# Deferring four FFN heads of batches 4 and 5 into the last round, moving the layernorm root product to the vector engine, and retiming around both

A Trainium2 kernel in raw Bass, reviewed for correctness before it was run.

## The reference

~~~python
import numpy as np
import jax
import jax.numpy as jnp
def _softmax(x, axis=-1):
    return jax.nn.softmax(x, axis=axis)
def _gelu(x):
    return jax.nn.gelu(x, approximate=True)
def _silu(x):
    return jax.nn.silu(x)
def _sigmoid(x):
    return jax.nn.sigmoid(x)
def _layernorm(x, axis=-1, eps=1e-05):
    m = jnp.mean(x, axis=axis, keepdims=True)
    v = jnp.var(x, axis=axis, keepdims=True)
    return (x - m) / jnp.sqrt(v + eps)
def _scatter_add(tgt, idx, src, axis=0):
    return tgt.at[idx].add(src)
def _segment_sum(src, seg, n):
    return jax.ops.segment_sum(src, seg, n)
kernel_name = 'mk_xattn_ffn_d1_seqx_r2_4e2d91'
def setup_inputs(seed: int=0):
    np.random.seed(seed)
    _w = jnp.asarray
    def _rec_inputs():
        import jax
        import jax.numpy as jnp
        _rk = jax.random.key(seed)
        x = -0.000125 + 0.9999 * jax.random.normal(jax.random.fold_in(_rk, 1), (8, 512, 2048), jnp.float32)
        _lenS = 512 - jax.random.randint(jax.random.fold_in(_rk, 7), (8,), 0, max(1, 512 // 4) + 1, jnp.int32)
        _lenS2 = 512 - jax.random.randint(jax.random.fold_in(_rk, 8), (8,), 0, max(1, 512 // 4) + 1, jnp.int32)
        _ctx_4096P = jax.random.normal(jax.random.fold_in(_rk, 11), (8, 16, 2048), jnp.float32)
        _ctx_4096c = jax.random.dirichlet(jax.random.fold_in(_rk, 511), 0.3 * jnp.ones((16,), jnp.float32), (8, 512))
        _ctx_4096t = jnp.einsum('bsk,bkd->bsd', _ctx_4096c, _ctx_4096P)
        _ctx_4096t = _ctx_4096t * jax.lax.rsqrt(jnp.mean(jnp.square(_ctx_4096t)) + 1e-12) * 0.953939
        ctx_4096 = -1.52775e-05 + 0.999936 * (_ctx_4096t + 0.3 * jax.random.normal(jax.random.fold_in(_rk, 611), (8, 512, 2048), jnp.float32))
        return (x, ctx_4096)
    x, ctx_4096 = _rec_inputs()
    def _L0_xattn_setup():
        import jax, jax.numpy as jnp
        import numpy as np
        B, C, D = (8, 512, 2048)
        GROUPS = 8
        ATTN_SCALE = 1.0
        RESID = 1.0
        EPS = 1e-05
        key = jax.random.key(seed)
        ks = jax.random.split(key, 9)
        s = 1.0 / np.sqrt(C)
        return {'inp_q': jax.random.normal(ks[0], (B, C, D), jnp.float32), 'inp_k': jax.random.normal(ks[1], (B, C, D), jnp.float32), 'inp_v': jax.random.normal(ks[2], (B, C, D), jnp.float32), 'Wt': jax.random.normal(ks[3], (C, C), jnp.float32) * s, 'Wp': jax.random.normal(ks[4], (C, C), jnp.float32) * s, 'Wg': jax.random.normal(ks[5], (C, C), jnp.float32) * s, 'Wz': jax.random.normal(ks[6], (C, C // GROUPS), jnp.float32) * s, 'gn_w': jax.random.normal(ks[7], (C,), jnp.float32), 'gn_b': jax.random.normal(ks[8], (C,), jnp.float32)}
    _L0_xattn_all = _L0_xattn_setup()
    _L0_xattn_in = {k: v for k, v in _L0_xattn_all.items() if k in ('Wt', 'Wp', 'Wg', 'Wz', 'gn_w', 'gn_b')}
    del _L0_xattn_all
    def _L0_ffn_setup():
        import jax, jax.numpy as jnp
        import numpy as np
        B, L, H, Dh, M = (4, 1024, 16, 128, 512)
        D = H * Dh
        key = jax.random.key(seed)
        kx, ku, kd, kp = jax.random.split(key, 4)
        x = jax.random.normal(kx, (B, L, D), dtype=jnp.float32)
        up = jax.random.normal(ku, (H, Dh, M), dtype=jnp.float32)
        down = jax.random.normal(kd, (H, M, Dh), dtype=jnp.float32)
        perm = jax.random.permutation(kp, D)
        return {'x': x, 'up': up, 'down': down, 'perm': perm}
    _L0_ffn_all = _L0_ffn_setup()
    _L0_ffn_in = {k: v for k, v in _L0_ffn_all.items() if k in ('up', 'down', 'perm')}
    del _L0_ffn_all
    return {'x': x, 'ctx_4096': ctx_4096, 'L0_xattn_Wt': _L0_xattn_in['Wt'], 'L0_xattn_Wp': _L0_xattn_in['Wp'], 'L0_xattn_Wg': _L0_xattn_in['Wg'], 'L0_xattn_Wz': _L0_xattn_in['Wz'], 'L0_xattn_gn_w': _L0_xattn_in['gn_w'], 'L0_xattn_gn_b': _L0_xattn_in['gn_b'], 'L0_ffn_up': _L0_ffn_in['up'], 'L0_ffn_down': _L0_ffn_in['down'], 'L0_ffn_perm': _L0_ffn_in['perm']}
def reference(x, ctx_4096, L0_xattn_Wt, L0_xattn_Wp, L0_xattn_Wg, L0_xattn_Wz, L0_xattn_gn_w, L0_xattn_gn_b, L0_ffn_up, L0_ffn_down, L0_ffn_perm):
    import jax
    import jax.numpy as jnp
    def _L0_xattn_ref(inp_q, inp_k, inp_v, Wt, Wp, Wg, Wz, gn_w, gn_b):
        import jax, jax.numpy as jnp
        import numpy as np
        B, C, D = (8, 512, 2048)
        GROUPS = 8
        ATTN_SCALE = 1.0
        RESID = 1.0
        EPS = 1e-05
        residual = inp_v * RESID
        t = jnp.einsum('oc,bcd->bod', Wt, inp_v)
        p = jnp.einsum('oc,bcd->bod', Wp, inp_q)
        g = jnp.einsum('oc,bcd->bod', Wg, inp_k)
        b, c, d = t.shape
        cg = c // GROUPS
        tg = t.reshape(b, GROUPS, cg * d)
        pg = p.reshape(b, GROUPS, cg * d)
        gg = g.reshape(b, GROUPS, cg * d)
        att = jnp.sum(pg * gg, axis=-1, keepdims=True) * ATTN_SCALE
        x = (att * tg).reshape(b, c, d)
        xg = x.reshape(b, GROUPS, cg, d)
        Wzg = Wz.reshape(GROUPS, cg, cg)
        y = jnp.einsum('goi,bgid->bgod', Wzg, xg).reshape(b, c, d)
        yg = y.reshape(b, GROUPS, cg * d)
        mu = jnp.mean(yg, axis=-1, keepdims=True)
        var = jnp.var(yg, axis=-1, keepdims=True)
        yn = ((yg - mu) * jax.lax.rsqrt(var + EPS)).reshape(b, c, d)
        return yn * gn_w[None, :, None] + gn_b[None, :, None] + residual
    def _L0_ffn_ref(x, up, down, perm):
        import jax, jax.numpy as jnp
        import numpy as np
        B, L, H, Dh, M = (4, 1024, 16, 128, 512)
        D = H * Dh
        b, l, Dm = x.shape
        h, d = (up.shape[0], up.shape[1])
        unperm = jnp.argsort(perm)
        t = x.reshape(b * l, Dm)
        t = t[:, perm]
        t = t.reshape(b * l, h, d)
        t = jnp.einsum('bhd,hdm->bhm', t, up)
        t = jax.nn.gelu(t, approximate=False)
        t = jnp.einsum('bhm,hmd->bhd', t, down)
        t = t.reshape(b * l, h * d)
        t = t[:, unperm]
        out = t.reshape(b, l, Dm)
        return out
    x = x + _L0_xattn_ref(_layernorm(x, axis=-1), ctx_4096, ctx_4096, L0_xattn_Wt, L0_xattn_Wp, L0_xattn_Wg, L0_xattn_Wz, L0_xattn_gn_w, L0_xattn_gn_b)
    x = x + _L0_ffn_ref(_layernorm(x, axis=-1), L0_ffn_up, L0_ffn_down, L0_ffn_perm)
    return x
_drawn_inputs = setup_inputs
def setup_inputs(seed=0):
    import zlib
    import numpy as np
    out = dict(_drawn_inputs(seed))
    spreads = {}
    factors = {'L0_xattn_gn_b': 8.0}
    for name, (base, spread) in spreads.items():
        noise = np.random.default_rng([zlib.crc32(name.encode()), seed]).standard_normal(out[name].shape)
        drawn = base * np.exp(spread * noise) if base else spread * noise
        out[name] = jnp.asarray(drawn.astype(out[name].dtype))
    for name, factor in factors.items():
        out[name] = (out[name] * factor).astype(out[name].dtype)
    return out
~~~

## The kernel before

This version passed the check below.

Parts that the change does not touch are left out, as marked.

~~~python
from collections import Counter, defaultdict
from contextlib import ExitStack
import concourse.bass as bass
from concourse import mybir
F32 = mybir.dt.float32
F32R = mybir.dt.float32r
I32 = mybir.dt.int32
U32 = mybir.dt.uint32
ALU = mybir.AluOpType
ACT = mybir.ActivationFunctionType
AXIS = mybir.AxisListType
B = 8
C = 512
D = 2048
P = 128
NT = C // P
W = 512
NQ = D // W
ND = D // P
NM = 4
EPS = 1e-5
NRAW = 3
NFB = 6
TURN = [(15.9, 19.0, 22.3, 25.5)] + [(13.5, 17.7, 22.8, 30.65)] + [(13.5, 17.7, 22.2, 27.8)] + [(13.5, 18.8, 22.6, 27.8)] * 4
SBT = 5
CJ = 4
UPS = (0, 2, 3)
LOCAL = 3
STAGE = {(0, 0): (0, 1), (0, 1): (2, 3), (1, 0): (4, 5), (1, 1): (0, 1)}
S_EARLY = ([(-1 + 0.2 * dt, 0.5 + 0.2 * dt) for dt in range(4)],
           [(2.0, 2.5), (2.25, 2.75), (3.0, 3.25), (3.5, 3.75)])
S_LOAD = (-13, -10, -7, -2.8, -1, 3.2, 4.8, 6.8)
YHEADS = {1: (8, 9), 2: (4, 5, 6, 7)}
S_FIRST = ((-5.9, -4.9, -3.9, -2.9), (-9.9, -7.9, -5.9, -3.9))
S_LATE = {4: 2.55, 5: 2.8, 6: 3.3, 7: 4.4}
def units(i):
    if i == 0:
        return []
    if i == 1:
        return [(h, [0]) for h in range(8, 16)]
    half = [8 * (i % 2) + h for h in range(8)]
    if i == 2:
        half = half[6:] + half[:6]
    ws = [(h, [i - 2, i - 1]) for h in half]
    if i == B - 1:
        rest = [8 * ((i + 1) % 2) + h for h in range(8)]
        ws = ws[:1] + [(h, [i - 1]) for h in rest] + ws[1:] + [(h, [i]) for h in range(ND)]
    return ws
def blocks(i):
    return NT - 2 if i > LOCAL else NT - 1 if i == LOCAL else NT
def sums(i):
    return range(2 if i == LOCAL else 0, 4)
class Counts:
    def __init__(self):
        self.n = Counter()
        self.at = {}
    def up(self, signal, *key, sem=None, by=1):
        sem = sem or signal
        assert (signal, *key) not in self.at, (signal, key)
        self.n[sem] += by
        self.at[(signal, *key)] = (sem, self.n[sem])
        return (sem, self.n[sem])
    def dma(self, signal, *key, sem=None, count=1):
        return self.up(signal, *key, sem=sem, by=16 * count)
def plan():
# ... lines 66 to 98 left out
    def s_hi(i, dt):
        free["shi", i, dt] = take(s_half(i, dt))
        slot["half", i, dt] = s_half(i, dt)[1:]
        give(n.up("shi", i, dt), ("raw", slot["s", i, dt // 2]))
        order.append(("s_hi", i, dt))
# ... lines 104 to 170 left out
    def s_fix(i, c1):
# ... lines 172 to 174 left out
        order.append(("s_fix", i, c1))
    def s_evh(i, c1):
        if c1 == 0:
            free["sev", i] = take(("R", 0, 0), ("R", 0, 1))
        t = n.up("sevh", i, c1)
        give(t, ("PP", c1 // 2, c1 % 2))
        order.append(("s_evh", i, c1))
    def s_evl(i, c1):
        t = n.up("sevl", i, c1)
        give(t, ("PP", c1 // 2, c1 % 2))
# ... lines 185 to 197 left out
    def bn_y(i, q, ot):
        n.up("bny", i, q, ot)
        order.append(("bn_y", i, q, ot))
    def aggr_y(i):
        free["mvy", i] = take(("mvy",))
        for ot in range(NT + 1):
# ... lines 204 to 227 left out
    def v_mm(i, ot):
# ... lines 229 to 234 left out
        order.append(("v_mm", i, ot))
    def v_att(i, ot):
        if ot == 0:
            free["att", i] = take(("att",))
# ... lines 239 to 272 left out
    def load_m(i, j):
# ... lines 274 to 276 left out
        order.append(("load_m", i, j))
    def s_dot(i, c1, g):
        if (c1, g) == (0, sums(i)[0]):
            free["dot", i] = take(("dot",))
        t = n.up("dot", i, c1, g)
        if g == sums(i)[-1]:
            give(t, ("PP", c1 // 2, c1 % 2))
            if c1 == NT - 1 or m_tile(i, c1) != m_tile(i, c1 + 1):
                give(t, ("raw", slot["m", i, m_tile(i, c1)]))
        order.append(("s_dot", i, c1, g))
    def dot_sum(i):
        free["half", i] = take(("half",))
        for g in sums(i):
            t = n.up("dsum", i, g)
# ... lines 291 to 294 left out
    def g_mean_mm(i):
        free["gm", i] = take(("PP", *g_bank(i)))
        give(n.up("gmm", i, 0), ("att",), *([("half",)] if i >= LOCAL else []))
        order.append(("g_mean_mm", i))
    def g_mean(i):
# ... lines 300 to 319 left out
    def mean_x1(i):
# ... lines 321 to 324 left out
        order.append(("mean_x1", i))
    def x1_piece(i, ct, hf):
        t = n.up("x1", i, ct, hf)
        give(t, ("X", ct))
        if (ct, hf) == (NT - 1, 1):
            give(t, ("A",))
        order.append(("x1_piece", i, ct, hf))
    def square_x1(i, ct, hf):
        k = 2 * ct + hf
        if k == 0:
            free["sq", i] = take(("sq",))
        if i < B - 1:
            free["sqj", i, k] = take(*banks(2 + k % 2))
        t = n.up("sq", i, ct, hf)
        if i < B - 1:
            give(t, *banks(2 + k % 2))
        order.append(("square_x1", i, ct, hf))
    def sum_sq(i):
        free["vr", i] = take(("vr",))
        give(n.up("vr", i), ("sq",))
        order.append(("sum_sq", i))
    def root_x1(i):
        free["sd", i] = take(("sd",))
        for k in range(3):
            t = n.up("rs2", i, k)
            if k == 0:
                give(t, ("vr",))
        order.append(("root_x1", i))
    def shift_x1(i):
        free["nm2", i] = take(("nm2",))
        n.up("nm2", i)
        t = n.up("mb", i)
        give(t, ("bc",), ("nm1",))
        order.append(("shift_x1", i))
    def store_sd(i):
        give(n.dma("vq", i, count=4), ("rowd",))
        order.append(("store_sd", i))
    def turn_sd(i):
        free["rowd", i] = take(("rowd",))
        give(n.up("tsd", i), ("sd",))
        order.append(("turn_sd", i))
    def spread_sd(i):
        free["sm", i] = take(("SM", i % 2))
        n.dma("sdmb", i, sem=f"sdmb{i % 2}")
        order.append(("spread_sd", i))
    def xln2(i, ct, half=None):
        t = n.up("xln2", i, ct) if half is None else n.up("xln2", i, ct, half)
        if ct == NT - 1 and half != 0:
            give(t, ("nm2",))
        order.append(("xln2", i, ct, half))
    def turn(i, q, ct):
        if ct == 0:
# ... lines 377 to 422 left out
    def g_hi(f, b):
        free["ghi", f] = take(("G", f % 2))
        n.up("ghi", f)
        order.append(("g_hi", f, b))
    def g_lo(f, b):
        n.up("glo", f)
        order.append(("g_lo", f, b))
    def resid(f, b):
        n.up("rmul", f)
        give(n.up("radd", f), ("SM", b % 2))
        order.append(("resid", f, b))
    def up_mm(f, p, k, w):
        slot["up", f, p] = k
        free["up", f, p] = take(*banks(k))
# ... lines 437 to 440 left out
        order.append(("up_mm", f, p, w))
    def gelu(f, p, kk, i):
        s = kk % 3
        buf = ("HX",) if s == 2 else ("R", parts(i)[0], s)
# ... lines 445 to 465 left out
    def constants():
        n.up("half", 0)
        n.up("half", 1)
        for k in range(4):
            n.up("avg", k)
        n.up("zero", 0)
        n.up("zero", 1)
        n.up("bd0")
        order.append(("constants",))
# ... lines 475 to 510 left out
    put(5.3, load_wp)
    put(8.0, wp_hi)
    put(8.1, wp_lo)
    put(21.5, keep_wp)
    put(9.5, fold_mm)
    for pr in range(2):
        put(10.5 + 0.1 * pr, fold_hi, pr)
        put(10.7 + 0.1 * pr, fold_lo, pr)
    for k, h in enumerate((10, 11, 12, 13, 14, 15, 0, 1, 2, 3)):
        t = 17 + 1.8 * k
        put(t, load_raw, h)
        put(t + 3.3, w_hi, h)
        put(t + 3.4, w_lo, h)
        put(t + 3.5, keep_w, h)
    base = [0, 36, 88, 156] + [223 + 66 * k for k in range(B - 4)]
    f = 0
    w = 0
    w_used = {}
    kept = []
    for i in range(B):
        s0 = base[i]
        nb = blocks(i)
        local = i >= LOCAL
        y0, v0, f0 = s0 + 16, s0 + 32, s0 + 32 + nb
        first = i == 0
        late = 1.0 if i == 1 else 0
        for k, h in enumerate(YHEADS.get(i, ())):
            put(y0 + (3.6, 5.6)[k // 2] + late, load_raw, h)
            put(y0 + 8.0 + 1.8 * k + late, w_hi, h)
            put(y0 + 8.1 + 1.8 * k + late, w_lo, h)
            put(y0 + 8.2 + 1.8 * k + late if k < len(YHEADS[i]) - 2 else f0 - 2.5, keep_w, h)
        for j in range(8):
            put(s0 + (-9 if (i, j) == (2, 2) else S_LOAD[j] if i > 1 else (-14, -10, -8)[j] if i and j < 3 else 2 * j - (5 if i or j else 10)), load_s, i, j)
        for dt in range(ND):
            t = s0 + (dt - 2.6 if i < 2 else S_FIRST[i > 2][dt] if dt < 4 else S_LATE.get(dt, dt - 2.6))
            put(t, s_hi, i, dt)
# ... lines 547 to 551 left out
        for q in range(NQ):
            for ct in range(NT):
                t = s0 + 6 + 2.1 * ct + 0.4 * q + (1.9 if ct == 3 else 0)
                t = 10.4 + 1.4 * ct + 0.22 * q if first else s0 + 11 + 2.1 * ct + 0.5 * q if i == 1 else t
                put(t, bn_x, i, ct, q)
        if first:
            for ct in range(NT):
                put(5.4 + 1.7 * ct, load_x, i, ct)
        put(y0 + 2.2 + late, aggr_x, i)
        put(y0 + (2.3 + late if i else 8), root_x, i)
        for q, t in enumerate((s0 + 9, s0 + 11, s0 + 13, y0 + 1.5 + late)):
            put(t, load_c, i, q)
        put(s0 + 12.6 if i > LOCAL else y0 + (12.4 if 0 < i < 3 else 4.2), load_wg, i)
        for q, t in enumerate((y0 - 3, y0 + 0.4, y0 + 4.3, y0 + 8.3)):
            put(t, y_hi, i, q)
            put(y0 + 9.15 if i > LOCAL and q == 3 else t + 0.2, y_lo, i, q)
        for q, t in enumerate((y0 - 1, y0 + 1.2, y0 + 2.6, y0 + 4.6)):
            for ct in range(NT):
                put(t + 0.25 * ct + late, row_c, i, q, ct)
                put(y0 - 1.5 + 2.4 * q + 0.5 * ct + 2 * late, add_c, i, q, ct)
        put(y0 + 5.8 + late, sum_c, i)
        put(y0 + 5.9 + late, store_sum, i)
        put(y0 + (7.1 if local else 7.6 + late), spread_sum, i)
        for c1 in range(NT):
            put(y0 + 10.0 + 0.55 * c1 if local else y0 + 11.3 + (0.6 if i < 2 else 0) + 0.6 * c1, s_fix, i, c1)
            put(y0 + 10.25 + 0.55 * c1 if local else y0 + 11.5 + (0.6 if i < 2 else 0) + 0.6 * c1, s_evh, i, c1)
            put(y0 + 10.9 + 0.55 * c1 if local else y0 + 12.2 + (0.6 if i < 2 else 0) + 0.6 * c1, s_evl, i, c1)
            for g in sums(i) if local else ():
                put(y0 + ((13.0, 14.2, 15.3, 16.6) if i == LOCAL else (12.7, 14.2, 15.7, 17.15))[c1] + 0.1 * g, s_dot, i, c1, g)
        if local:
            put(y0 + (17.2 if i == LOCAL else 17.7), dot_sum, i)
            for j, t in enumerate((6.2, 9.0) if i == LOCAL else (4.4, 6.2, 9.3, 13.2)):
                put(y0 + t, load_m, i, j)
        if i == LOCAL:
            put(f0 + 4, keep_wg)
        if i in (LOCAL, LOCAL + 1):
            r = i - LOCAL
            put(s0 + 1.2, load_ab, r)
            put(s0 + 4.0, ab_hi, r)
            put(s0 + 4.3, ab_lo, r)
            for e in range(2):
                put(s0 + 8.85 + 1.2 * e, m_mm, r, e)
                for pr in range(2):
                    t = s0 + 9.25 + 1.2 * (e + pr * e) + 0.05 * pr
                    put(t, m_ev, r, e, pr)
                    put(t + 0.4, store_m, r, e, pr)
        for q in range(NQ):
            for ot in range(NT):
                put(y0 + 4 * q + ot, y_mm, i, q, ot)
            for pr in range(2):
                t = y0 + 4 * q + 2 * pr + (3 if (i, q, pr) == (2, 3, 0) else 2)
                put(t, y_ev, i, q, pr)
                for e in range(2):
                    put(t + 0.6 + 0.5 * e, bn_y, i, q, 2 * pr + e)
        if i:
            put(s0 + 12.5 if i > LOCAL else y0 + 1, load_wph, i)
            put(y0 + 12.1, load_wpl, i)
        for ot in range(nb):
            put(v0 + ot + (0.5 if i and ot == nb - 1 else 0), v_mm, i, ot)
            put(v0 + ot + ((1.4 if i else 0.5) if ot == nb - 1 else 0.95), v_att, i, ot)
        put(v0 + nb - 0.6, aggr_y, i)
        later = 0 < i < B - 1
        gs0 = f0 + (3.9 if later else 0)
        put(gs0 + 1.2, g_mean_mm, i)
        put(gs0 + 1.25, g_mean, i)
        put(gs0 + (2.5 if later else 2.3), g_var_mm, i)
        put(gs0 + (2.55 if later else 2.35), g_var_a, i)
        put(gs0 + (2.6 if later else 2.4), g_root, i)
        put(gs0 + (3.9 if first or later else 5.25), g_var_b, i)
        last = i == B - 1
        for k in range(8):
            ct, hf = k // 2, k % 2
            t = f0 + 5 + 0.8 * k if first else f0 + 3.25 + 2 * (k + 2) if last else base[i + 1] - 0.3 + 0.95 * k
            put(t, x1_piece, i, ct, hf)
            put(t + (1.2 if last else 0.9), square_x1, i, ct, hf)
            if hf and not last:
                put(t + 0.1, load_x, i + 1, ct)
        put(gs0 + (4.1 if first or later else 5.26), mean_x1, i)
        e = f0 + 12 if first else f0 + 22.8 if last else base[i + 1] + 8.6
        put(e, sum_sq, i)
        put(e + 0.1, root_x1, i)
        put(e + 0.9, shift_x1, i)
        put(e + 1.8, turn_sd, i)
        put(e + 1.9, store_sd, i)
        put(f0 + 43 if last else f0 + 29.5 if i == 0 else e + 5, spread_sd, i)
        for ct in range(NT):
            for half in range(2 if last else 0):
                put(e + 1.1 + 1.5 * (4 * half + ct), xln2, i, ct, half)
            if not last:
                put(e + 1.1 + (0.6 if first else 0.9) * ct, xln2, i, ct)
        for q in range(NQ):
            t = base[i + 1] + TURN[i][q] if not last else e + (6.2, 8.9, 12.1, 14.7)[q]
            for ct in range(NT):
                put(t + (0.6 if last else 0.08 if (i, q) == (1, 3) else 0.25) * ct, turn, i, q, ct)
            put(t + 3 if last else base[i + 1] + (32 if i == 1 else 28.8 if i >= LOCAL - 1 else 28.3) if q == NQ - 1 else t + 1.3, store_x, i, q)
        ws = units(i)
        gs = [(b, h, x) for x, (h, bs) in enumerate(ws) for b in bs]
        if 1 < i < B - 1:
            gs[1], gs[2] = gs[2], gs[1]
        end = len(gs)
        for g, (b, h, x) in enumerate(gs):
            lead = f0 + 2 * g
            tg = max(lead - 6.5, v0 - 1)
            if i == 1 and g < 3:
                tg = v0 - 3.6 + 0.1 * g
            elif g == 0:
                tg = y0 + 7.9 if i == 2 else v0 - 3
            elif 1 < i < B - 1 and g == 1:
                tg = y0 + 13.3 if i == 2 else v0 - 2.2
            put(tg, gather, f, b, h, (g + (4 if i > 1 else 0)) % NFB)
            put(lead - (2.45 if g else 3.9 if i == 2 else 3.0), g_hi, f, b)
            put(lead - (2.1 if g else 3.7 if i == 2 else 1.7 if i > LOCAL else 2.8), g_lo, f, b)
            put(lead - 2.05, resid, f, b)
            for p in range(2):
                kk = 2 * g + p
                left = 2 * end - kk
                tu = f0 + (kk - 1 if kk else -1)
                td = f0 + kk + 1.5
                if left < 3:
                    td = f0 + 2 * end + (-0.5 * left if last else (1.5, 0)[left - 1])
                put(tu, up_mm, f, p, UPS[(kk - 2 * end) % 3], w + x)
                put(tu + 0.6, gelu, f, p, kk, i)
                put(tu + 1.2, h_lo, f, p)
                put(td, dn_mm, f, p, w + x)
                w_used[w + x] = (tu + 0.55, td + 0.55)
            put(td + 0.45, add_r, f)
            put(td + 0.6, scatter, f, b, h)
            f += 1
        for x, (h, bs) in enumerate(ws):
            for j in range(2):
                if x < 2 and i < 3:
                    kept.append((w + x, j, h))
                    continue
                if w + x in (2, 3):
                    t = f0 + 0.1 + 0.02 * (2 * x + j)
                else:
                    t = w_used[{4: 0, 5: 1, 6: 4, 7: 5}.get(w + x, w + x - 2)][j]
                t = max(t, (s0 + 2 if i > LOCAL else y0 + 7) + 2 * x) if x < 2 else t
                put(t, load_w, w + x, h, j)
        w += len(ws)
    for t, _, stage, a in sorted(tasks, key=lambda t: t[:2]):
        stage(*a)
# ... lines 694 to 706 left out
def build_in(nc, ctx, x, cx, xT, cT, Wt, WpT, Wg, WpS, WgS, WzT, gnw, gnb, up, down, perm, outs):
    def sb(name, shape, dt=F32):
        return ctx.enter_context(nc.sbuf_tensor(name, shape, dt))
# ... lines 710 to 712 left out
    S = {name: ctx.enter_context(nc.semaphore("s_" + name)) for name in total}
    PP = [ctx.enter_context(nc.psum_tensor(f"PP{k}", [P, 2, 512], F32)) for k in range(4)]
    X = sb("X", [P, NT, D])
    Z = sb("Z", [P, NT, D])
    R = [sb(f"R{k}", [P, 8, 512], F32R) for k in range(3)]
    HX = sb("HX", [P, 4, 512], F32R)
    RAW = [sb(f"RAW{k}", [P, 4, 512]) for k in range(NRAW)]
    WC = sb("WC", [P, 2, NT, C], F32R)
    WW = [sb(f"WW{k}", [P, 4, 512], F32R) for k in range(2)]
    GG = sb("GG", [P, 4, 512], F32R)
    G = [GG[:, 2 * k:2 * k + 2, :] for k in range(2)]
    FB = sb("FB", [P, NFB, 512])
    SMM = sb("SMM", [P, 4, 512])
    SM = [SMM[:, 2 * k:2 * k + 2, :].rearrange("p a n -> p (a n)").rearrange("p (r k c) -> p k r c", r=4, k=2)
# ... lines 727 to 731 left out
    ag = sb("ag", [P, 4])
    perm_sb = sb("perm_sb", [P, ND], I32)
    gw = sb("gw", [P, NT])
    gb = sb("gb", [P, NT])
    half = sb("half", [P, 2, NT])
    bn1 = sb("bn1", [P, NT, NQ * 6])
    bny = sb("bny", [P, NT, NQ * 6])
# ... lines 739 to 758 left out
    xg_d = [nc.dram_tensor(f"xg_scratch{b}", [D, C], F32, kind="Internal") for b in range(B)]
    w_d = nc.dram_tensor("w_scratch", [ND, P, 4, 512], F32, kind="Internal")
    m_d = nc.dram_tensor("m_scratch", [NT, P, 4, C], F32, kind="Internal")
    wg_d = nc.dram_tensor("wg_scratch", [P, 4, 256], F32, kind="Internal")
    wp_d = nc.dram_tensor("wp_scratch", [P, 8, 512], F32, kind="Internal")
    vs_d = nc.dram_tensor("vs_scratch", [B, C], F32, kind="Internal")
    vq_d = nc.dram_tensor("vq_scratch", [B, 4, 2, P], F32, kind="Internal")
# ... lines 766 to 810 left out
    def tensor(eng):
        pe = Passed(eng, S)
        for stage, *a in order:
# ... lines 814 to 830 left out
            elif stage == "s_mm":
# ... lines 832 to 835 left out
                eng.matmul(s_bank(c1), hi[:, 0, part(c1)], lo[:, 1, :], start=False,
                           stop=(dt == ND - 1)).then_inc(S["smm"], 1)
            elif stage == "y_mm":
                i, q, ot = a
# ... lines 840 to 930 left out
    def scalar(eng):
        act = Passed(eng, S)
        for stage, *a in order:
# ... lines 934 to 981 left out
            elif stage == "s_evh":
# ... lines 983 to 988 left out
                eng.activation(R[0][:, c1, :], s_bank(c1), ACT.Identity,
                               scale=rs[:, 0, c1:c1 + 1]).then_inc(S["sevh"], 1)
            elif stage == "square_x1":
                i, ct, hf = a
                k = 2 * ct + hf
                cs = slice(hf * 1024, (hf + 1) * 1024)
                act.wait_ge(*at["nm1", i, 1])
                act.wait_ge(*at["x1", i, ct, hf])
                if k == 0:
                    for t in free["sq", i]:
# ... lines 999 to 1005 left out
                eng.activation(junk, Z[:, ct, cs], ACT.Square, bias=nm1[:, 1, ct:ct + 1], scale=1.0,
                               accum_out=sq[:, ct, hf:hf + 1]).then_inc(S["sq"], 1)
            elif stage == "xln2":
                i, ct, half = a
                cs = slice(0, D) if half is None else slice(half * 1024, (half + 1) * 1024)
                act.wait_ge(*at["rs2", i, 1])
                act.wait_ge(*at["nm2", i])
                act.wait_ge(*at["x1", i, ct, 1])
                eng.activation(Z[:, ct, cs], Z[:, ct, cs], ACT.Identity, bias=nm2[:, ct:ct + 1],
                               scale=rs[:, 1, ct:ct + 1]).then_inc(S["xln2"], 1)
            elif stage == "g_hi":
                f, b = a
# ... lines 1018 to 1029 left out
    def vector(eng):
        dve = Passed(eng, S)
        for stage, *a in order:
            if stage == "constants":
                eng.memset(half[:, 0, :], -0.5).then_inc(S["half"], 1)
                eng.memset(half[:, 1, :], 0.5).then_inc(S["half"], 1)
                eng.memset(avg[:], 0.0).then_inc(S["avg"], 1)
                dve.wait_ge(*at["avg", 0])
                eng.memset(avg[0:64, 0:64], 1.0 / 64).then_inc(S["avg"], 1)
                eng.memset(avg[64:128, 64:128], 1.0 / 64).then_inc(S["avg"], 1)
                eng.memset(every[:], 1.0 / 64).then_inc(S["avg"], 1)
                eng.memset(colc[:], 0.0).then_inc(S["zero"], 1)
                eng.memset(cold[:], 0.0).then_inc(S["zero"], 1)
                eng.memset(Z[:, 0, 1024:1536], 0.0).then_inc(S["bd0"], 1)
            elif stage == "ab_lo":
# ... lines 1045 to 1062 left out
            elif stage == "dot_sum":
# ... lines 1064 to 1068 left out
                for g in sums(i):
                    eng.tensor_tensor_reduce(out=dotj[:, g, :], in0=dot[:, g, :], in1=rs[:, 0, :], scale=1.0, scalar=0.0,
                                             op0=ALU.mult, op1=ALU.add, accum_out=ag[:, g:g + 1]).then_inc(S["dsum"], 1)
            elif stage == "fold_lo":
                pr = a[0]
# ... lines 1074 to 1080 left out
            elif stage == "aggr_x":
# ... lines 1082 to 1088 left out
                for t in free["nmu", i]:
                    dve.wait_ge(*t)
                eng.tensor_scalar(nmu[:], mv1[:, :, 0], -1.0, None, ALU.mult).then_inc(S["nmu"], 1)
            elif stage == "s_lo":
                i, dt = a
# ... lines 1094 to 1108 left out
            elif stage == "sum_c":
# ... lines 1110 to 1112 left out
                for t in free["scol", i]:
                    dve.wait_ge(*t)
                dve.wait_ge(*at["zero", 0])
                if i:
                    dve.wait_ge(*at["sst", i - 1, "total"])
# ... lines 1118 to 1122 left out
                eng.scalar_tensor_tensor(out=scol[:], in0=mv1[:, :, 0], scalar=float(D), in1=colc[:, 0:NT],
                                         op0=ALU.mult, op1=ALU.add).then_inc(S["sst"], 1)
            elif stage == "s_fix":
                i, c1 = a
                dve.wait_ge(*at["smm", i, ND - 1, c1])
                dve.wait_ge(*at["sb", i])
                dve.wait_ge(*at["nmu", i])
# ... lines 1130 to 1165 left out
            elif stage == "g_mean":
# ... lines 1167 to 1176 left out
                dve.wait_ge(*at["gst", i, "diff"])
                eng.tensor_tensor(sm[:, 1, :], sm[:, 0, :], sm[:, 0, :], ALU.mult).then_inc(gst, 1)
                dve.wait_ge(*at["gst", i, "square"])
                eng.tensor_tensor(sm[:, 2, :], sm[:, 1, :], mvy[:, :, 1], ALU.add).then_inc(gst, 1)
                if i >= LOCAL:
                    dve.wait_ge(*at["gst", i, "high"])
                eng.tensor_scalar(sm[:, 3, :], gm[:, 0, :], 64.0, None, ALU.mult).then_inc(gst, 1)
            elif stage == "g_var_a":
                i = a[0]
                gst = S["gst"]
                dve.wait_ge(*at["gmm", i, 1])
                dve.wait_ge(*at["gst", i, "att"])
                eng.tensor_tensor(sm[:, 4, :], g_bank(i)[:, 8:12], sm[:, 3, :], ALU.mult).then_inc(gst, 1)
                dve.wait_ge(*at["gst", i, "va"])
                eng.tensor_tensor(sm[:, 4, :], sm[:, 4, :], sm[:, 3, :], ALU.mult).then_inc(gst, 1)
            elif stage == "g_var_b":
                i = a[0]
                gst = S["gst"]
                dve.wait_ge(*at["gpw", i, 1])
                eng.tensor_tensor(sm[:, 0, :], rs[:, 2, :], sm[:, 3, :], ALU.mult).then_inc(gst, 1)
                dve.wait_ge(*at["gst", i, "r"])
                dve.wait_ge(*at["gw",])
                for t in free["A", i]:
                    dve.wait_ge(*t)
                eng.tensor_tensor(sm[:, 5, :], sm[:, 0, :], gw[:], ALU.mult).then_inc(gst, 1)
                dve.wait_ge(*at["gst", i, "A"])
                eng.tensor_tensor(sm[:, 1, :], gm[:, 1, :], sm[:, 5, :], ALU.mult).then_inc(gst, 1)
                dve.wait_ge(*at["gst", i, "mA"])
                dve.wait_ge(*at["gb",])
# ... lines 1206 to 1208 left out
            elif stage == "mean_x1":
                i = a[0]
                dve.wait_ge(*at["gst", i, "A"])
                for t in free["nm1", i]:
                    dve.wait_ge(*t)
                eng.tensor_tensor(nm1[:, 0, :], sm[:, 5, :], mvy[:, :, 0], ALU.mult).then_inc(S["nm1"], 1)
                dve.wait_ge(*at["nm1", i, 0])
                eng.scalar_tensor_tensor(out=nm1[:, 1, :], in0=scol[:], scalar=-1.0 / D, in1=nm1[:, 0, :],
                                         op0=ALU.mult, op1=ALU.subtract).then_inc(S["nm1"], 1)
            elif stage == "x1_piece":
                i, ct, hf = a
                cs = slice(hf * 1024, (hf + 1) * 1024)
                dve.wait_ge(*at["gst", i, "A"])
                dve.wait_ge(*at["yev", i, NQ - 1, ct // 2])
                dve.wait_ge(*at["xc", i, NQ - 1, ct])
                eng.scalar_tensor_tensor(out=Z[:, ct, cs], in0=Z[:, ct, cs], scalar=sm[:, 5, ct:ct + 1],
                                         in1=X[:, ct, cs], op0=ALU.mult, op1=ALU.add).then_inc(S["x1"], 1)
            elif stage == "sum_sq":
                i = a[0]
                dve.wait_ge(*at["sq", i, NT - 1, 1])
                for t in free["vr", i]:
                    dve.wait_ge(*t)
                eng.tensor_reduce(vr[:], sq[:], AXIS.X, ALU.add).then_inc(S["vr"], 1)
            elif stage == "shift_x1":
                i = a[0]
                dve.wait_ge(*at["rs2", i, 1])
                dve.wait_ge(*at["nm1", i, 1])
                for t in free["nm2", i]:
                    dve.wait_ge(*t)
                eng.tensor_tensor(nm2[:], nm1[:, 1, :], rs[:, 1, :], ALU.mult).then_inc(S["nm2"], 1)
                dve.wait_ge(*at["zero", 1])
                if i:
                    dve.wait_ge(*at["tsd", i - 1])
                dve.wait_ge(*at["gst", i, "bc"])
                eng.tensor_tensor(sd[:, 1, :], bc[:], nm1[:, 1, :], ALU.subtract).then_inc(S["mb"], 1)
            elif stage == "turn_sd":
                i = a[0]
                dve.wait_ge(*at["rs2", i, 2])
                dve.wait_ge(*at["mb", i])
                for t in free["rowd", i]:
                    dve.wait_ge(*t)
                eng.transpose(rowd[:], cold[:]).then_inc(S["tsd"], 1)
            elif stage == "turn":
                i, q, ct = a
                dve.wait_ge(*(at["xln2", i, ct] if i < B - 1 else at["xln2", i, ct, q // 2]))
                if ct == 0:
                    for t in free["tb", i, q]:
                        dve.wait_ge(*t)
                eng.transpose(tb_tile(i, q)[:, :, ct, :],
                              Z[:, ct, cols(q)].rearrange("p (b j) -> p b j", j=32)).then_inc(S["tr"], 1)
            elif stage == "g_lo":
                f, b = a
                dve.wait_ge(*at["ghi", f])
# ... lines 1262 to 1274 left out
    def gpsimd(eng):
        pool = Passed(eng, S)
        for stage, *a in order:
            if stage == "wp_lo":
                pool.wait_ge(*at["wph",])
                eng.tensor_tensor(GG[:], RAW[slot["wp"]][:], f32(HX[:]), ALU.subtract).then_inc(S["wpl"], 1)
            elif stage == "load_raw":
                h = a[0]
                for t in free["rw", h]:
                    pool.wait_ge(*t)
                eng.dma_start(raw_tile(h)[:, 0, :], up[h]).then_inc(S[slot["rw", h][1]], 16)
                eng.dma_start(raw_tile(h)[:, 1, :].rearrange("p (t d) -> p t d", t=NM),
                              down[h].rearrange("(t p) d -> p t d", p=P)).then_inc(S[slot["rw", h][1]], 16)
            elif stage == "w_hi":
                h = a[0]
                if h == 11:
                    pool.wait_ge(*at["slo", 0, ND - 1])
                pool.wait_ge(*at["rw", h])
                for t in free["wsp", h]:
                    pool.wait_ge(*t)
                eng.tensor_copy(WW[h % 2][:, 0:4:2, :], raw_tile(h)).then_inc(S["whi"], 1)
            elif stage == "w_lo":
                h = a[0]
                k = h % 2
                pool.wait_ge(*at["whi", h])
                eng.tensor_tensor(WW[k][:, 1:4:2, :], raw_tile(h), f32(WW[k][:, 0:4:2, :]),
                                  ALU.subtract).then_inc(S["wlo"], 1)
            elif stage == "keep_w":
                h = a[0]
                pool.wait_ge(*at["wlo", h])
                eng.dma_start(w_d[h], f32(WW[h % 2][:])).then_inc(S[f"wk{h % 2}"], 16)
            elif stage == "root_x":
                i = a[0]
                pool.wait_ge(*at["mv1", i, NT - 1])
                eng.tensor_scalar(ve[:, 0, :], mv1[:, :, 1], EPS, None, ALU.add).then_inc(S["ve1"], 1)
                pool.wait_ge(*at["ve1", i])
                pool.wait_ge(*at["half", 1])
                for t in free["rs1", i]:
                    pool.wait_ge(*t)
                eng.tensor_tensor(rs[:, 0, :], ve[:, 0, :], half[:, 0, :], ALU.pow).then_inc(S["rs1"], 1)
            elif stage == "root_x1":
                i = a[0]
                pool.wait_ge(*at["vr", i])
                eng.tensor_scalar(ve[:, 1, :], vr[:], 1.0 / D, EPS, ALU.mult, ALU.add).then_inc(S["rs2"], 1)
                pool.wait_ge(*at["rs2", i, 0])
                if i:
                    pool.wait_ge(*at["xln2", i - 1, NT - 1])
                eng.tensor_tensor(rs[:, 1, :], ve[:, 1, :], half[:, 0, :], ALU.pow).then_inc(S["rs2"], 1)
                pool.wait_ge(*at["zero", 1])
                for t in free["sd", i]:
                    pool.wait_ge(*t)
                eng.tensor_tensor(sd[:, 0, :], ve[:, 1, :], half[:, 1, :], ALU.pow).then_inc(S["rs2"], 1)
            elif stage == "g_root":
                i = a[0]
                pool.wait_ge(*at["gst", i, "vaa"])
                eng.tensor_scalar(ve[:, 2, :], sm[:, 4, :], EPS, None, ALU.add).then_inc(S["gpw"], 1)
                pool.wait_ge(*at["gpw", i, 0])
                eng.tensor_tensor(rs[:, 2, :], ve[:, 2, :], half[:, 0, :], ALU.pow).then_inc(S["gpw"], 1)
            elif stage == "gather":
                f, b, h = a
                for t in free["g", f]:
                    pool.wait_ge(*t)
                for q in range(NQ):
                    pool.wait_ge(*at["xg", b, q])
                pool.wait_ge(*at["perm",])
                eng.indirect_dma_start(out=rows_of(f), out_offset=None, in_=xg_d[b][:, :],
                                       in_offset=perm_of(h)).then_inc(S[f"fb{slot['fb', f]}"], 16)
            elif stage == "add_c" and a[0]:
                i, q, ct = a
                pool.wait_ge(*at["c", i, q])
                pool.wait_ge(*at["x", i, ct])
                pool.wait_ge(*at["bn1", i, ct, NQ - 1])
                eng.tensor_tensor(X[:, ct, cols(q)], X[:, ct, cols(q)], RAW[slot["c", i, q]][:, ct, :],
                                  ALU.add).then_inc(S["xc"], 1)
            elif stage == "resid":
                f, b = a
                pool.wait_ge(*at["ghi", f])
                pool.wait_ge(*at["glo", f])
                pool.wait_ge(*at["sdmb", b])
                rows = rows_of(f).rearrange("p (r c) -> p r c", r=4)
                eng.tensor_tensor(rows, rows, SM[b % 2][:, 0],
                                  ALU.mult).then_inc(S["rmul"], 1)
                pool.wait_ge(*at["rmul", f])
                eng.tensor_tensor(rows, rows, SM[b % 2][:, 1],
                                  ALU.add).then_inc(S["radd"], 1)
            elif stage == "scatter":
                f, b, h = a
                pool.wait_ge(*at["rr", f])
                eng.indirect_dma_start(out=outs[b][:, :], out_offset=perm_of(h), in_=rows_of(f),
                                       in_offset=None).then_inc(S[f"sc{slot['fb', f]}"], 16)
    def sync(eng):
        sp = Passed(eng, S)
        for stage, *a in order:
# ... lines 1368 to 1419 left out
            elif stage == "load_wg":
# ... lines 1421 to 1432 left out
                nb = blocks(a[0])
                eng.dma_start(RAW[k][:, 0:nb, :], Wg[0:nb * P, :].rearrange("(t p) o -> p t o", p=P)).then_inc(
                    S[f"raw{k}"], 16)
            elif stage == "keep_wg":
# ... lines 1437 to 1519 left out
def kernel(x, ctx_4096, L0_xattn_Wt, L0_xattn_Wp, L0_xattn_Wg, L0_xattn_Wz, L0_xattn_gn_w, L0_xattn_gn_b,
# ... lines 1521 to 1537 left out
    for name, a in ins.items():
        a = np.ascontiguousarray(a)
        arrays["in_" + name] = a
        args.append(nc.dram_tensor("in_" + name, a.shape, mybir.dt.from_np(a.dtype), kind="ExternalInput").ap())
    args.append([nc.dram_tensor(f"out_{b}", (2048, 512), F32, kind="ExternalOutput").ap() for b in range(8)])
# ... lines 1543 to 1548 left out
~~~

## The change

Round 6 now runs only four of its eight head units, and the other four run at the start of round 7. The last attention phase therefore starts 16 time units earlier, and its layernorm chain gets more FFN work to overlap with. The second gpsimd power that gave sqrt(var + eps) becomes a vector product of `ve` and `rs`, which shortens the gpsimd chain. Stage times, the PSUM rotation of `up_mm` and the loads of the spread scale are moved to fit.

~~~diff
--- before.py
+++ after.py
@@ -25,8 +25,9 @@
 SBT = 5
 CJ = 4
 UPS = (0, 2, 3)
 LOCAL = 3
+DEFER = 4
 STAGE = {(0, 0): (0, 1), (0, 1): (2, 3), (1, 0): (4, 5), (1, 1): (0, 1)}
 S_EARLY = ([(-1 + 0.2 * dt, 0.5 + 0.2 * dt) for dt in range(4)],
            [(2.0, 2.5), (2.25, 2.75), (3.0, 3.25), (3.5, 3.75)])
 S_LOAD = (-13, -10, -7, -2.8, -1, 3.2, 4.8, 6.8)
@@ -41,11 +42,14 @@
     half = [8 * (i % 2) + h for h in range(8)]
     if i == 2:
         half = half[6:] + half[:6]
     ws = [(h, [i - 2, i - 1]) for h in half]
+    if i == B - 2:
+        ws = ws[:8 - DEFER]
     if i == B - 1:
         rest = [8 * ((i + 1) % 2) + h for h in range(8)]
-        ws = ws[:1] + [(h, [i - 1]) for h in rest] + ws[1:] + [(h, [i]) for h in range(ND)]
+        older = [(h, [i - 3, i - 2]) for h in rest[8 - DEFER:]]
+        ws = older + ws[:1] + [(h, [i - 1]) for h in rest] + ws[1:] + [(h, [i]) for h in range(ND)]
     return ws
 def blocks(i):
     return NT - 2 if i > LOCAL else NT - 1 if i == LOCAL else NT
 def sums(i):
@@ -343,17 +347,16 @@
         free["vr", i] = take(("vr",))
         give(n.up("vr", i), ("sq",))
         order.append(("sum_sq", i))
     def root_x1(i):
-        free["sd", i] = take(("sd",))
-        for k in range(3):
-            t = n.up("rs2", i, k)
-            if k == 0:
-                give(t, ("vr",))
+        give(n.up("rs2", i, 0), ("vr",))
+        n.up("rs2", i, 1)
         order.append(("root_x1", i))
     def shift_x1(i):
         free["nm2", i] = take(("nm2",))
         n.up("nm2", i)
+        free["sd", i] = take(("sd",))
+        n.up("sdv", i)
         t = n.up("mb", i)
         give(t, ("bc",), ("nm1",))
         order.append(("shift_x1", i))
     def store_sd(i):
@@ -522,8 +525,9 @@
         put(t + 3.3, w_hi, h)
         put(t + 3.4, w_lo, h)
         put(t + 3.5, keep_w, h)
     base = [0, 36, 88, 156] + [223 + 66 * k for k in range(B - 4)]
+    base[B - 1] -= 4 * DEFER
     f = 0
     w = 0
     w_used = {}
     kept = []
@@ -573,12 +577,12 @@
         put(y0 + 5.9 + late, store_sum, i)
         put(y0 + (7.1 if local else 7.6 + late), spread_sum, i)
         for c1 in range(NT):
             put(y0 + 10.0 + 0.55 * c1 if local else y0 + 11.3 + (0.6 if i < 2 else 0) + 0.6 * c1, s_fix, i, c1)
-            put(y0 + 10.25 + 0.55 * c1 if local else y0 + 11.5 + (0.6 if i < 2 else 0) + 0.6 * c1, s_evh, i, c1)
-            put(y0 + 10.9 + 0.55 * c1 if local else y0 + 12.2 + (0.6 if i < 2 else 0) + 0.6 * c1, s_evl, i, c1)
+            put(y0 + 10.25 + 0.55 * c1 + (0.2 if (i, c1) == (LOCAL, 3) else 0) if local else y0 + 11.5 + (0.6 if i < 2 else 0) + 0.6 * c1, s_evh, i, c1)
+            put(y0 + 10.9 + 0.55 * c1 + (0.2 if (i, c1) == (LOCAL, 3) else 0) if local else y0 + 12.2 + (0.6 if i < 2 else 0) + 0.6 * c1, s_evl, i, c1)
             for g in sums(i) if local else ():
-                put(y0 + ((13.0, 14.2, 15.3, 16.6) if i == LOCAL else (12.7, 14.2, 15.7, 17.15))[c1] + 0.1 * g, s_dot, i, c1, g)
+                put(y0 + ((13.0, 14.2, 15.3, 16.6) if i == LOCAL else (12.7, 14.2, 15.7, 17.25))[c1] + 0.1 * g, s_dot, i, c1, g)
         if local:
             put(y0 + (17.2 if i == LOCAL else 17.7), dot_sum, i)
             for j, t in enumerate((6.2, 9.0) if i == LOCAL else (4.4, 6.2, 9.3, 13.2)):
                 put(y0 + t, load_m, i, j)
@@ -607,10 +611,10 @@
             put(s0 + 12.5 if i > LOCAL else y0 + 1, load_wph, i)
             put(y0 + 12.1, load_wpl, i)
         for ot in range(nb):
             put(v0 + ot + (0.5 if i and ot == nb - 1 else 0), v_mm, i, ot)
-            put(v0 + ot + ((1.4 if i else 0.5) if ot == nb - 1 else 0.95), v_att, i, ot)
-        put(v0 + nb - 0.6, aggr_y, i)
+            put(v0 + ot + ((0.52 if i > LOCAL else 1.4 if i else 0.5) if ot == nb - 1 else 0.95), v_att, i, ot)
+        put(v0 + nb - (0.4 if i > LOCAL else 0.6), aggr_y, i)
         later = 0 < i < B - 1
         gs0 = f0 + (3.9 if later else 0)
         put(gs0 + 1.2, g_mean_mm, i)
         put(gs0 + 1.25, g_mean, i)
@@ -620,28 +624,28 @@
         put(gs0 + (3.9 if first or later else 5.25), g_var_b, i)
         last = i == B - 1
         for k in range(8):
             ct, hf = k // 2, k % 2
-            t = f0 + 5 + 0.8 * k if first else f0 + 3.25 + 2 * (k + 2) if last else base[i + 1] - 0.3 + 0.95 * k
+            t = f0 + 5 + 0.8 * k if first else f0 + 7.25 + (0, 2, 6, 8, 10, 14, 16, 18)[k] if last else base[i + 1] - 0.3 + 0.95 * k
             put(t, x1_piece, i, ct, hf)
-            put(t + (1.2 if last else 0.9), square_x1, i, ct, hf)
+            put(t + (1.4 if last else 0.9), square_x1, i, ct, hf)
             if hf and not last:
                 put(t + 0.1, load_x, i + 1, ct)
         put(gs0 + (4.1 if first or later else 5.26), mean_x1, i)
-        e = f0 + 12 if first else f0 + 22.8 if last else base[i + 1] + 8.6
+        e = f0 + 12 if first else f0 + 27.0 if last else base[i + 1] + 8.6
         put(e, sum_sq, i)
         put(e + 0.1, root_x1, i)
-        put(e + 0.9, shift_x1, i)
-        put(e + 1.8, turn_sd, i)
-        put(e + 1.9, store_sd, i)
-        put(f0 + 43 if last else f0 + 29.5 if i == 0 else e + 5, spread_sd, i)
+        put(e + (2.3 if last else 0.9), shift_x1, i)
+        put(e + (2.6 if last else 1.8), turn_sd, i)
+        put(e + (2.7 if last else 1.9), store_sd, i)
+        put(f0 + 59 if last else f0 + 29.5 if i == 0 else base[i + 1] + 44.2 if i == B - 2 else e + 5, spread_sd, i)
         for ct in range(NT):
             for half in range(2 if last else 0):
-                put(e + 1.1 + 1.5 * (4 * half + ct), xln2, i, ct, half)
+                put(e + 3.65 + (0, 2, 6, 8, 10, 14, 16, 18)[4 * half + ct], xln2, i, ct, half)
             if not last:
                 put(e + 1.1 + (0.6 if first else 0.9) * ct, xln2, i, ct)
         for q in range(NQ):
-            t = base[i + 1] + TURN[i][q] if not last else e + (6.2, 8.9, 12.1, 14.7)[q]
+            t = base[i + 1] + TURN[i][q] if not last else e + (12.7, 15.3, 22.3, 24.7)[q]
             for ct in range(NT):
                 put(t + (0.6 if last else 0.08 if (i, q) == (1, 3) else 0.25) * ct, turn, i, q, ct)
             put(t + 3 if last else base[i + 1] + (32 if i == 1 else 28.8 if i >= LOCAL - 1 else 28.3) if q == NQ - 1 else t + 1.3, store_x, i, q)
         ws = units(i)
@@ -659,18 +663,18 @@
             elif 1 < i < B - 1 and g == 1:
                 tg = y0 + 13.3 if i == 2 else v0 - 2.2
             put(tg, gather, f, b, h, (g + (4 if i > 1 else 0)) % NFB)
             put(lead - (2.45 if g else 3.9 if i == 2 else 3.0), g_hi, f, b)
-            put(lead - (2.1 if g else 3.7 if i == 2 else 1.7 if i > LOCAL else 2.8), g_lo, f, b)
+            put(lead - (2.1 if g else 3.7 if i == 2 else 2.15 if i > LOCAL else 2.8), g_lo, f, b)
             put(lead - 2.05, resid, f, b)
             for p in range(2):
                 kk = 2 * g + p
                 left = 2 * end - kk
                 tu = f0 + (kk - 1 if kk else -1)
                 td = f0 + kk + 1.5
                 if left < 3:
                     td = f0 + 2 * end + (-0.5 * left if last else (1.5, 0)[left - 1])
-                put(tu, up_mm, f, p, UPS[(kk - 2 * end) % 3], w + x)
+                put(tu, up_mm, f, p, UPS[(kk + 1 if last else kk - 2 * end) % 3], w + x)
                 put(tu + 0.6, gelu, f, p, kk, i)
                 put(tu + 1.2, h_lo, f, p)
                 put(td, dn_mm, f, p, w + x)
                 w_used[w + x] = (tu + 0.55, td + 0.55)
@@ -1236,15 +1240,18 @@
                 for t in free["nm2", i]:
                     dve.wait_ge(*t)
                 eng.tensor_tensor(nm2[:], nm1[:, 1, :], rs[:, 1, :], ALU.mult).then_inc(S["nm2"], 1)
                 dve.wait_ge(*at["zero", 1])
+                for t in free["sd", i]:
+                    dve.wait_ge(*t)
+                eng.tensor_tensor(sd[:, 0, :], ve[:, 1, :], rs[:, 1, :], ALU.mult).then_inc(S["sdv"], 1)
                 if i:
                     dve.wait_ge(*at["tsd", i - 1])
                 dve.wait_ge(*at["gst", i, "bc"])
                 eng.tensor_tensor(sd[:, 1, :], bc[:], nm1[:, 1, :], ALU.subtract).then_inc(S["mb"], 1)
             elif stage == "turn_sd":
                 i = a[0]
-                dve.wait_ge(*at["rs2", i, 2])
+                dve.wait_ge(*at["sdv", i])
                 dve.wait_ge(*at["mb", i])
                 for t in free["rowd", i]:
                     dve.wait_ge(*t)
                 eng.transpose(rowd[:], cold[:]).then_inc(S["tsd"], 1)
@@ -1314,17 +1321,15 @@
                 eng.tensor_tensor(rs[:, 0, :], ve[:, 0, :], half[:, 0, :], ALU.pow).then_inc(S["rs1"], 1)
             elif stage == "root_x1":
                 i = a[0]
                 pool.wait_ge(*at["vr", i])
+                if i:
+                    pool.wait_ge(*at["sdv", i - 1])
                 eng.tensor_scalar(ve[:, 1, :], vr[:], 1.0 / D, EPS, ALU.mult, ALU.add).then_inc(S["rs2"], 1)
                 pool.wait_ge(*at["rs2", i, 0])
                 if i:
                     pool.wait_ge(*at["xln2", i - 1, NT - 1])
                 eng.tensor_tensor(rs[:, 1, :], ve[:, 1, :], half[:, 0, :], ALU.pow).then_inc(S["rs2"], 1)
-                pool.wait_ge(*at["zero", 1])
-                for t in free["sd", i]:
-                    pool.wait_ge(*t)
-                eng.tensor_tensor(sd[:, 0, :], ve[:, 1, :], half[:, 1, :], ALU.pow).then_inc(S["rs2"], 1)
             elif stage == "g_root":
                 i = a[0]
                 pool.wait_ge(*at["gst", i, "vaa"])
                 eng.tensor_scalar(ve[:, 2, :], sm[:, 4, :], EPS, None, ALU.add).then_inc(S["gpw"], 1)
~~~

## The check

The check is the build for the chip, then a run in the instruction-level simulator with its race detector on. The run must end, and the outputs must be finite and agree with the reference within bounds. The ways it can end:

A. it passes
B. a data race: two accesses to the same memory (SBUF, PSUM or DRAM) that nothing orders, a PSUM bank conflict among them
C. a semaphore race: a wait that different increments can meet, or an increment or clear that is not ordered with a wait and can change what the wait sees
D. deadlock or hang: instructions wait on each other for ever, whether the build finds the cycle, the simulator stops, or the run times out
E. NaN or inf turns up in an output or on the way
F. wrong values: finite, but they differ from the reference by more than the check allows
G. a read of memory that was never written or still holds another tile's data, or an access out of bounds
H. the build refuses the kernel: no space, an operand or instruction that the hardware rules do not allow, or a check of the builder such as low-precision accumulation
I. the chip stops the program with an error

## The review, before the run

**Coverage of work.** Round 6 keeps heads 0..3 for batches [4, 5]. In round 7, `older` is `rest[4:]`, heads 4..7, with `[i - 3, i - 2]` = [4, 5]. Heads 8..15 for [5, 6], 0..7 for [6] and 0..15 for [7] follow. Every (batch, head) pair is scattered once. Round 6 has 8 gathers, so f0(6) + 16 = 389 + 16 = 405, the new `base[7]`.

**SM buffers (two, by batch parity).** This is the main hazard of deferral, because batch 4's scale must outlive its old slot.
- f0(7) = 439. The last batch 4 `resid` is g = 6, at 439 + 12 - 2.05 = 448.95.
- `spread_sd(6)` is at 405 + 44.2 = 449.2, and batch 6 first needs it at g = 9, 454.95.
- The last batch 5 `resid` is g = 30, at 496.95. `spread_sd(7)` is at 498 and batch 7 starts at g = 32, 500.95.
- Each take follows its last give and precedes its first reader. The `sdmb` waits keep their order.

**FB slots.** Round 6 ends on slots 4 and 5, and round 7 begins on the same two. Those scatters are planned at about 404 and 407. The new gathers are at 434 and 436, and `free["g", f]` guards them.

**Weights.** Round 6 takes w = 40..43 and round 7 starts at 44, so parity holds. `w_used[42]` and `w_used[43]` exist, and the first loads are clamped to s0 + 2 and s0 + 4.

**PSUM.**
- In round 7, `kk + 1` keeps the old starting sequence PP2, PP3, PP0.
- In round 6, `end` = 8 changes the start to PP3, PP0, PP2. The tail is still PP0, PP2, PP3.
- PP3 is taken at v0 + 1. The final `y_ev` is planned at v0, and `bn_y` gives no bank, so it should be reading Z.
- PP0 is taken at v0 + 2. The last `v_att` moved from v0 + 2.4 to v0 + 1.52, just after its `v_mm` at v0 + 1.5, so it gives its bank in time.
- f stays even at the start of both rounds, so parity-based choices are unchanged.

**Vector order near v0 + 1.5.** The last `v_att` now precedes `s_dot(3, 3)` at v0 + 1.55. It needs `v_mm(1)`, which sits behind `up_mm` kk = 0; neither should need that dot. `dot_sum` is later, at v0 + 1.7. `aggr_y` at v0 + 1.6 follows the last `bn_y` at v0 + 1.1.

**New product.** `sd[:, 0]` is written by the vector engine after `rs2, i, 1`, which covers both `ve[:, 1]` and `rs[:, 1]`.
- Reuse of `sd` waits on `free["sd", i]`, the preceding `tsd`.
- `turn_sd` waits on `sdv` and `mb`.
- Gpsimd waits on `sdv, i - 1` before overwriting `ve`, and on `xln2` before `rs`; that wait also covers the `nm2` read.
- `rs2` is counted twice in the plan and incremented twice. `sdv` has one increment per batch, and its semaphore comes from `total`.
- ve · ve^-0.5 equals the square root up to rounding, and EPS keeps it finite.

**Last-round chain.** The last square is at f0 + 26.65 and `sum_sq` at f0 + 27. `shift_x1` is at e + 2.3 and the first `xln2` at e + 3.65. Half 0 ends at e + 11.65 before `turn` at 12.7; half 1 ends at 21.65 before 22.3. The last `store_x` is at f0 + 54.7, and batch 7's first gather is at f0 + 57.5. `xln2`, `x1` and `sq` indices remain monotone in time, so a wait on the last index, such as `sq, i, NT - 1, 1`, covers the earlier ones.

**Transition to round 7.** `load_s` starts at f0(6) + 3, after the last dots release RAW. The tail now leaves `R[2]` half 0 until `dn_mm` at base + 1.5; the first late `s_hi`, at base + 2.55, writes `R[0]`.

The place that deserves the least trust is the start of round 6, where the rotated PSUM order depends on bank maps left out of the listing. An ownership mistake there could show as a race.

A 85%, B 5%, C 1%, D 3%, E 0.5%, F 2%, G 0.5%, H 2.5%, I 0.5%
Forecast: A

## The result

The version passed the check. It also gave the right result on a Trainium2 chip.

## Which parts matter

Each of these was run through the same check:

- the change without its part at lines 663 to 1240 (from `put(lead - (2.1 if g else 3.7 if i == 2 else 1.7 if i > LOCAL else 2.8`) of the kernel before: deadlocked ("DeadlockException: Deadlock detected! / simulate(): machine quiescent with 6 timeline(s) still parked — deadlock: /   core 0 I-10211: parked on SemWait { wait: SyncWait { sync_type: semaphore, id: 168, ant_name: Some("s_tr"), wait_mode: sem_ge_imm, wait_value: Some(1), wait_reg: None }, receive_overhead_ns: 4 }")

## Why

**The new product and its semaphore.** This is the only place that a run with a part left out decides.

The plan counts `n.up("sdv", i)` once per batch in `shift_x1`. The vector engine meets that count with `eng.tensor_tensor(sd[:, 0, :], ve[:, 1, :], rs[:, 1, :], ALU.mult).then_inc(S["sdv"], 1)`. Two later waits depend on it: `dve.wait_ge(*at["sdv", i])` in `turn_sd`, and `pool.wait_ge(*at["sdv", i - 1])` in gpsimd's `root_x1`.

The left-out part held this product, the `g_lo` time and the `up_mm` rotation. That run deadlocked, with a timeline parked on `s_tr` at `wait_value: Some(1)`. The code order on the vector engine explains it. For batch 0, f0 is 36 and e is 48, so `shift_x1` stands at 48.9, `turn_sd` at 49.8 and the first `turn` at 51.9.

- Without the product nothing raises `sdv`, so the vector engine stops at `turn_sd`.
- `turn`, the stage that raises `S["tr"]`, lies behind it, so a wait for the first increment of `s_tr` never ends.

The printed message does not name the parked engine. The other two pieces cannot explain a stop in batch 0: the rotation differs only when `last` holds, and the `g_lo` time only when `i > LOCAL`.

**Reuse of `ve`, `rs` and `sd`.** The product reads `ve[:, 1]` and `rs[:, 1]` after `dve.wait_ge(*at["rs2", i, 1])`. Gpsimd may not overwrite `ve[:, 1]` for the next batch until `sdv` of the previous one has come. The `rs[:, 1]` write follows that wait and the one on `xln2`. `sd` is guarded by `free["sd", i]`, whose take moved into the plan's `shift_x1` along with the write. Without the `sdv, i - 1` wait, that order would rest on a longer chain: `turn_sd` waits on `sdv`, the next batch's `sum_sq` comes after it on the vector engine, and `root_x1` waits on the `vr` that `sum_sq` raises (not run).

**Values.** `rs[:, 1]` is `ve[:, 1]` to the power -0.5, so the product is the square root up to rounding. EPS is added before the power.

**Life of the spread scale.** There are two `SM` buffers, chosen by batch parity, and deferral lengthens the life of batch 4. With f0(7) = 439:

- The last `resid` of batch 4 is at 448.95, `spread_sd` of batch 6 at 449.2, and batch 6's first `resid` at 454.95.
- The last `resid` of batch 5 is at 496.95, `spread_sd` of batch 7 at 498, and batch 7's first `resid` at 500.95.

Had `spread_sd` of batch 6 stayed at `e + 5`, it would stand at 418.6, before batch 4's deferred `resid` stages. The take could then not include their gives (not run).

**PSUM rotation.** Round 7 now has 48 gathers, 96 half steps, where it had 40 and 80. Since -80 is 1 modulo 3, `kk + 1` keeps the old start PP2, PP3, PP0. The unchanged formula would start at PP0 (not run alone). Round 6 now starts PP3, PP0, PP2, and the full version passed with the race detector on.

**Coverage.** Round 6 keeps heads 0 to 3 for batches 4 and 5, and `older` carries heads 4 to 7 for the same two. Each pair is gathered and scattered once.

**Not settled.** No run isolates the rotation, the move of `g_lo`, the early last `v_att`, or the new `spread_sd` times. Several bank maps stand in lines left out, so those orders rest on the pass of the whole.

## On a chip

The check counts a PSUM bank conflict among its races, as far as the simulator models the chip. Two engines that do meet in one PSUM bank and quadrant are a case that the Trainium skill's page "PSUM — Partial Sum Buffer" says the chip reports as an error, with mostly wrong data for colliding readers. Here the stated result agrees for the run made: the version also gave the right result on a Trainium2 chip.

## The review in hindsight

The forecast was right. The deciding steps were the counts for the new semaphore ("`sdv` has one increment per batch") and the `SM` times worked out with numbers for both parities. The left-out run confirms that the `sdv` increment carries the later vector stages.

There are gaps. The review does not mention the 0.2 added to `s_evh` and `s_evl` at `(LOCAL, 3)`, nor the last round's new `turn_sd` and `store_sd` times. Nor does it mention the move of the first `g_lo` from 1.7 to 2.15 before `lead` for `i > LOCAL`, although that may reorder vector work ahead of the early `v_att`. Counting it out gives its place: f0 is v0 + 2, so `g_lo` moves from v0 + 0.3 to v0 - 0.15. That is still after `g_hi` at v0 - 1, and before both `up_mm` at v0 + 1 and `v_att` at v0 + 1.52.

The remark that neither stage "should need that dot" was left as an assumption. Bank maps in lines left out would be needed to close it.

## What to carry to other kernels

When a computation moves from one engine to another, check that every wait for its old increment is replaced, that the new increment is emitted once for each planned count, and that the next overwrite of its inputs waits for the new reader. A planned count without its instruction, on a semaphore that nothing else raises, stalls each engine that waits for it, and the hang may surface on a semaphore raised by a stage further down a stalled engine's queue, as `s_tr` did here. When work is deferred, recompute the last reader of every alternating buffer and place the next writer after it.
